# A change to a kernel

A Trainium2 kernel in raw Bass. Each change is traced through the code before it is run; then its result is given, and at the end why.

## The inputs

From the reference program:

~~~python
kernel_name = 'mk_decoder_preln_d1_seqx_r4_6d44ad'
~~~

The reference program's inputs, by name, type and shape:

~~~text
x: float32 [8, 512, 512]
ctx_1024: float32 [8, 64, 256]
mask_BxS2_bf1: bool [8, 64]
L0_attn_Wq: float32 [16, 512, 32]
L0_attn_bq: float32 [16, 32]
L0_attn_Wk: float32 [16, 512, 32]
L0_attn_bk: float32 [16, 32]
L0_attn_Wv: float32 [16, 512, 32]
L0_attn_bv: float32 [16, 32]
L0_attn_Wo: float32 [512, 512]
L0_attn_bo: float32 [512]
L0_xattn_Wq: float32 [512, 2048]
L0_xattn_Wk: float32 [256, 1024]
L0_xattn_Wv: float32 [256, 1024]
L0_xattn_Wo: float32 [2048, 512]
L0_ffn_A: float32 [8, 64, 512]
L0_ffn_Bw: float32 [8, 512, 64]
L0_ffn_Wg: float32 [8, 512]
~~~

## The kernel

This version passes the check below. Parts that the changes do not touch are left out, as marked.

~~~python
import concourse.bass as bass
from concourse import mybir
from concourse.alu_op_type import AluOpType as ALU
from contextlib import ExitStack
F32 = mybir.dt.float32
F32R = mybir.dt.float32r
F16 = mybir.dt.float16
BF16 = mybir.dt.bfloat16
U8 = mybir.dt.uint8
ACT = mybir.ActivationFunctionType
AX = mybir.AxisListType.X
P = 128
B, T, D = 8, 512, 512
TT = T // P
KT = D // P
H, HD = 16, D // 16
QUADS = H * HD // P
HQ = H // QUADS
XH, XG, XD = 16, 8, 128
S = 64
DC = 256
CT = DC // P
E, R = 8, 64
# ... lines 24 to 26 left out
def raw(ap):
    return ap.bitcast(F32)
def product(nc, out, lhs, rhs, start, stop):
    pairs = [(lhs[0], rhs[0]), (lhs[0], rhs[1]), (lhs[1], rhs[0])]
    for n, (a, b) in enumerate(pairs):
        last = nc.tensor.matmul(out, a, b, start=start and n == 0, stop=stop and n == 2)
    return last
def wait_all(engine, *waits):
    values = [v if isinstance(v, int) else engine.snap(v) for _, v in waits]
    for (sem, _), v in zip(waits, values):
        engine.wait_ge(sem, v)
def cross_products(nc, w_group, ctx_t, m_dram, vw_dram, w_self, self_split, x, xn, ident, vw_out, vw_stored):
    HH = XH // XG
    BP = B // 2
    KV = 2 * CT * XD
    COLS = KV + 2 * HH * D
    USES, BANKS = 2 + HH * KT + BP * HH, 6
    assert USES % BANKS == 0
    BS = B * S
    with ExitStack() as ctx:
        def sb(name, shape, dt):
            return ctx.enter_context(nc.sbuf_tensor("c_" + name, shape, dt))
        def sem(name):
            return ctx.enter_context(nc.semaphore("c_" + name))
        c_raw = sb("c_raw", [P, CT, BS], F32)
        c_hi, c_lo = (sb(f"c_{n}", [P, CT, BS], F32R) for n in ("hi", "lo"))
        w_raw = sb("w_raw", [P, 2, COLS], F32)
        w_hi, w_lo = (sb(f"w_{n}", [P, 2, COLS], F32R) for n in ("hi", "lo"))
        kv_hi, kv_lo = (sb(f"kv_{n}", [P, 2, 2, BS], F32R) for n in ("hi", "lo"))
# ... lines 56 to 61 left out
        bank = [ctx.enter_context(nc.psum_tensor(f"c_bank{n}", [P, 512], F32)) for n in range(BANKS)]
# ... lines 63 to 118 left out
        def _(pool):
# ... lines 120 to 136 left out
        def _(act):
# ... lines 138 to 170 left out
            nc.scalar.activation(w_hi[:, 0, KV:], w_raw[:, 0, KV:], ACT.Copy).then_inc(w_hi_ready, 1)
# ... lines 172 to 179 left out
        def _(dve):
            dve.wait_ge(ctx_hi_ready, 1)
            nc.vector.tensor_tensor(c_lo[:, :, :], c_raw[:, :, :], raw(c_hi[:, :, :]), ALU.subtract).then_inc(ctx_lo_ready, 1)
            def split_self(k):
                dve.wait_ge(ws_hi_ready, 2 * k + 2)
                nc.vector.scalar_tensor_tensor(ws_lo[:, k, 0:D], ws_raw[:, k % 2, 0:D], HD ** -0.5, raw(ws_hi[:, k, 0:D]),
                                               ALU.mult, ALU.subtract).then_inc(ws_lo_ready, 1)
                nc.vector.tensor_tensor(ws_lo[:, k, D:], ws_raw[:, k % 2, D:], raw(ws_hi[:, k, D:]), ALU.subtract).then_inc(ws_lo_ready, 1)
            dve.wait_ge(kv0_hi_ready, 1)
            nc.vector.tensor_tensor(w_lo[:, 0, 0:KV], w_raw[:, 0, 0:KV], raw(w_hi[:, 0, 0:KV]), ALU.subtract).then_inc(kv0_lo_ready, 1)
            dve.wait_ge(w_hi_ready, 1)
            nc.vector.tensor_tensor(w_lo[:, 0, KV:], w_raw[:, 0, KV:], raw(w_hi[:, 0, KV:]), ALU.subtract).then_inc(w_lo_ready, 1)
            split_self(0)
            def group(n, par, self_tile=None):
# ... lines 194 to 206 left out
                dve.wait_ge(vw_stored, n * 64 + 64)
                for u in range(3 + HH * KT, USES, 2):
                    bp, h = divmod(u - 2 - HH * KT, HH)
                    dve.wait_ge(bank_full, n * USES + u + 1)
                    nc.vector.tensor_copy(vw_out[:, bp, h, :], bank[u % BANKS][:, :]).then_inc(vw_by_dve, 1)
            with dve.Fori(0, XG // 2 - 1) as i:
# ... lines 213 to 221 left out
            nc.vector.tensor_scalar(var_eps[:, :], moments[:, :, 1], EPS, None, ALU.add).then_inc(var_ready, 1)
            group(XG - 2, 0, 1)
            dve.wait_ge(rstd_ready, 1)
            for t in range(TT):
                nc.vector.tensor_scalar(xn[:, t, :], xn[:, t, :], moments[:, t, 0:1], rstd[:, t:t + 1], ALU.subtract, ALU.mult)
            group(XG - 1, 1, 2)
            split_self(3)
        @block.tensor
        def _(pe):
            pe.wait_ge(ctx_lo_ready, 1)
            def group(n, par, first):
                if first:
# ... lines 234 to 236 left out
                def drained(u):
                    before, m = (u - BANKS, n) if u >= BANKS else (u - BANKS + USES, n - 1)
                    if u < BANKS and first:
                        return
                    if before < 2:
                        pe.wait_ge(kv_lo_ready, m * 2 + before + 1)
                    elif before < 2 + HH * KT:
                        pe.wait_ge((m_by_act, m_by_dve)[before % 2], m * 4 + (before - 2) // 2 + 1)
                    else:
                        pe.wait_ge((vw_by_act, vw_by_dve)[before % 2], m * 4 + (before - 2 - HH * KT) // 2 + 1)
                for kv, kind in enumerate("kv"):
                    drained(kv)
                    for t in range(CT):
                        last = product(nc, bank[kv][:, :], [wslice(w, par, kind)[:, t, :] for w in (w_hi, w_lo)],
                                       [c[:, t, :] for c in (c_hi, c_lo)], t == 0, t == CT - 1)
                    last.then_inc(bank_full, 1)
                pe.wait_ge(kv_lo_ready, n * 2 + 1)
                if first:
                    pe.wait_ge(w_lo_ready, 1)
                for u in range(2, 2 + HH * KT):
                    h, t = divmod(u - 2, KT)
                    drained(u)
                    product(nc, bank[u % BANKS][:, :], [wslice(w, par, "q")[:, h, t * P:(t + 1) * P] for w in (w_hi, w_lo)],
                            [k[:, par, 0, :] for k in (kv_hi, kv_lo)], True, True).then_inc(bank_full, 1)
                pe.wait_ge(kv_lo_ready, n * 2 + 2)
                for u in range(2 + HH * KT, USES):
                    bp, h = divmod(u - 2 - HH * KT, HH)
                    drained(u)
                    product(nc, bank[u % BANKS][:, :], [v[:, par, 1, bp * P:(bp + 1) * P] for v in (kv_hi, kv_lo)],
                            [wslice(w, par, "o")[:, h, :] for w in (w_hi, w_lo)], True, True).then_inc(bank_full, 1)
            group(0, 0, True)
            group(1, 1, False)
# ... lines 269 to 332 stand in the diff
        def pb(name):
            return ctx.enter_context(nc.psum_tensor("a_" + name, [P, 512], F32))
        def sem(name):
            return ctx.enter_context(nc.semaphore("a_" + name))
        w_hi, w_lo = self_split
        bias = sb("bias", [P, 3, QUADS], F32)
        bias_q = sb("bias_q", [P, QUADS], F32)
        bo_all = sb("bo_all", [P, D], F32)
        ident_bf = sb("ident_bf", [P, P], BF16)
        causal = sb("causal", [P, P], F32)
        causal_bf = sb("causal_bf", [P, P], BF16)
        minus_half = sb("minus_half", [P, TT], F32)
        x_res = sb("x_res", [P, TT, D], F32)
        stats = sb("stats", [P, TT, 6], F32)
        moments = sb("moments", [P, TT, 2], F32)
        beat = sb("beat", [P, TT], F32)
        var_eps = sb("var_eps", [P, TT], F32)
        rstd = sb("rstd", [P, TT], F32)
        xt_hi, xt_lo = (sb(f"xt_{n}", [P, KT, T], F32R) for n in ("hi", "lo"))
# ... lines 352 to 370 stand in the diff
        var_ready, rstd_ready, xn_ready = sem("var_ready"), sem("rstd_ready"), sem("xn_ready")
# ... lines 372 to 392 stand in the diff
            half, pair = divmod(u, 2)
# ... lines 394 to 416 stand in the diff
                    sp.dma_start(x1_dram[b, t * P:(t + 1) * P, :], x_res[:, t, :]).then_inc(x1_stored, 16)
            sp.dma_start(bias[:, :, :], bias_self).then_inc(small_loaded, 16)
# ... lines 419 to 439 stand in the diff
            sp.wait_ge(x1_stored, B * TT * 16)
        @block.gpsimd
        def _(pool):
            nc.gpsimd.memset(causal[:, :], 0.0).then_inc(consts_pool, 1)
            nc.gpsimd.memset(minus_half[:, :], -0.5).then_inc(consts_pool, 1)
            pool.wait_ge(consts_pool, 2)
            nc.gpsimd.affine_select(out=causal[:, :], in_=causal[:, :], compare_op=ALU.is_ge, fill=MASKED,
                                    base=0, pattern=[[-1, P]], channel_multiplier=1).then_inc(consts_pool, 1)
            pool.wait_ge(small_loaded, 32)
            def reciprocal_deviation(b):
                pool.wait_ge(var_ready, b)
                nc.gpsimd.tensor_tensor(rstd[:, :], var_eps[:, :], minus_half[:, :], ALU.pow).then_inc(rstd_ready, 1)
# ... lines 452 to 478 stand in the diff
                b, kind, n = use
# ... lines 480 to 534 stand in the diff
            dve.wait_ge(consts_pool, 3)
            nc.vector.tensor_copy(causal_bf[:, :], causal[:, :]).then_inc(consts_ready, 1)
            def ln_stats(b, t):
                dve.wait_ge(x_loaded, b * 16)
                nc.vector.bn_stats(stats[:, t, :], xn[:, t, :]).then_inc(stats_ready, 1)
# ... lines 540 to 543 left out
            def ln_variance(b):
                dve.wait_ge(moments_ready, 2 * TT * b)
                nc.vector.tensor_scalar(var_eps[:, :], moments[:, :, 1], EPS, None, ALU.add).then_inc(var_ready, 1)
            def ln_normalise(b, t):
                dve.wait_ge(rstd_ready, b)
                nc.vector.tensor_scalar(xn[:, t, :], xn[:, t, :], moments[:, t, 0:1], rstd[:, t:t + 1],
                                        ALU.subtract, ALU.mult).then_inc(xn_ready, 1)
            def low_part(use):
                b, kind, n = use
# ... lines 553 to 636 stand in the diff
            def step_of_product(use, k):
                b, kind, n = use
                u, out = NUMBER[use], bank_of(use)
                if k == 0:
                    if kind == "xt" and b:
                        pe.wait_ge(xn_ready, b * TT)
                    if kind == "yt":
                        pe.wait_ge(y_ready, b * GROUPS + (n + 1) * TT)
                    if u > 1 and use not in TAIL_BANK:
                        pe.wait_ge(gemm_drained, drained(USES[u - 2]))
                if kind in ("xt", "yt"):
                    for t in range(TT):
                        last = nc.tensor.transpose(out[:, t * P:(t + 1) * P], (xn if kind == "xt" else y)[:, t, n * P:(n + 1) * P],
                                                   ident[:, :])
                elif kind == "qk":
# ... lines 652 to 658 stand in the diff
                    t, k4 = divmod(k, KT)
                    col, tok = WV + half * D // 2, (pair * 2 + t) * P
                    last = product(nc, out[:, t * D // 2:(t + 1) * D // 2], [xt[:, k4, tok:tok + P] for xt in (xt_hi, xt_lo)],
                                   [w[:, k4, col:col + D // 2] for w in (w_hi, w_lo)], k4 == 0, k4 == KT - 1)
# ... lines 663 to 752 stand in the diff
    HALF = XG // 2
    PAIRS = HS // P
    MW = XG * KT * 2 * S
    assert MW == XG * D and MW == KT * 2 * D
# ... lines 757 to 761 left out
    with ExitStack() as ctx:
        def sb(name, shape, dt):
            return ctx.enter_context(nc.sbuf_tensor("b_" + name, shape, dt))
        def pb(name, shape=(P, 512)):
            return ctx.enter_context(nc.psum_tensor("b_" + name, list(shape), F32))
        def sem(name):
            return ctx.enter_context(nc.semaphore("b_" + name))
        vw_raw = sb("vw_raw", [P, MW], F32)
        m_hi, m_lo = ([sb(f"m{p}_{n}", [P, MW], F32R) for p in range(2)] for n in ("hi", "lo"))
        vw_hi, vw_lo = (sb(f"vw_{n}", [P, MW], F32R) for n in ("hi", "lo"))
        we_hi, we_lo = (sb(f"we_{n}", [P, KT, 2 * D], F32R) for n in ("hi", "lo"))
        wg_raw = sb("wg_raw", [P, KT, E], F32)
        wg = sb("wg", [P, KT, 2, E], F32R)
        ident = sb("ident", [P, P], F32)
# ... lines 776 to 786 left out
        xt2_hi, xt2_lo = (sb(f"xt2_{n}", [P, KT, P], F32R) for n in ("hi", "lo"))
        xt3_hi, xt3_lo = (sb(f"xt3_{n}", [P, KT, P], F32R) for n in ("hi", "lo"))
        row_max = sb("row_max", [P, XH], F32)
# ... lines 790 to 792 left out
        probs = sb("probs", [P, XH, S], F32)
        pt_hi, pt_lo = (sb(f"pt_{n}", [P, PAIRS, P], F32R) for n in ("hi", "lo"))
# ... lines 795 to 805 left out
        ht_hi, ht_lo = (sb(f"ht_{n}", [P, KT, P], F32R) for n in ("hi", "lo"))
        turn = [pb(f"turn{n}") for n in range(3)]
        score = pb("score", (P, 2, 512))
        summed = pb("summed")
        hid, gate = pb("hid"), pb("gate")
# ... lines 811 to 814 left out
        CHUNKS = 4
# ... lines 816 to 830 left out
        pt_full, pt_hi_ready, pt_ready = sem("pt_full"), sem("pt_hi_ready"), sem("pt_ready")
        score_full, masked, max_ready, shifted, exp_ready = sem("score_full"), sem("masked"), sem("max_ready"), sem("shifted"), sem("exp_ready")
        sum_ready, inv_ready, scale_ready, probs_ready = sem("sum_ready"), sem("inv_ready"), sem("scale_ready"), sem("probs_ready")
# ... lines 834 to 857 left out
        def _(sp):
            def load_x1(tile):
                b, t, _ = tile
# ... lines 861 to 865 left out
            def step(b, t, par):
                done, ahead, made_tile = neighbour(b, t, -1), neighbour(b, t, 3), neighbour(b, t, -3)
# ... lines 868 to 882 left out
                if made_tile:
                    _, mt, n = made_tile
# ... lines 885 to 901 left out
        def _(pool):
# ... lines 903 to 916 left out
            def step(b, t, par):
                done, far = neighbour(b, t, -1), neighbour(b, t, 2)
# ... lines 919 to 1257 left out
def build(nc, x, mask, w_group, ctx_t, w_self, bias_self, bo, w_experts, w_gate, out):
    m_dram = nc.dram_tensor("m_dram", [B, P, XG, KT * 2 * S], F32, kind="Internal").ap()
    vw_dram = nc.dram_tensor("vw_dram", [B, P, XG, D], F32, kind="Internal").ap()
    x1_dram = nc.dram_tensor("x1_dram", [B, T, D], F32, kind="Internal").ap()
    with ExitStack() as ctx:
        shared = ctx.enter_context(nc.sbuf_tensor("shared", [P, XG * D], F32))
        vw_stored = ctx.enter_context(nc.semaphore("vw_stored"))
        with ExitStack() as inner:
            self_split = [inner.enter_context(nc.sbuf_tensor(f"w_self_{n}", [P, KT, 4 * D], F32R)) for n in ("hi", "lo")]
            xn = inner.enter_context(nc.sbuf_tensor("xn", [P, TT, D], F32))
            ident = inner.enter_context(nc.sbuf_tensor("ident", [P, P], F32))
# ... lines 1269 to 1279 left out
    heads = [np.asarray(w).transpose(1, 0, 2).reshape(D, H * HD) for w in (L0_attn_Wq, L0_attn_Wk, L0_attn_Wv)]
# ... lines 1281 to 1300 left out
~~~

## The check

Each version is built for the chip and then run in the instruction-level simulator with its race detector on. The run must end, and the outputs must be finite and agree with the reference within bounds. A version can fail by a data race, a semaphore race, a deadlock, NaN or inf, wrong values, a read of memory that it has not written, or a refusal by the build. The simulator fills memory that was never written with NaN and refuses most reads of bytes that still belong to an earlier tile. The race detector takes semaphore waits and drains, with what follows from them, as order. Queue order serves between TensorE's matmuls and transposes, except in the row-tile case below; on another engine it does not order a compute instruction's write after an earlier compute instruction's read, whatever the distance. It also counts as data races, when nothing orders them, two engines on one PSUM bank and 32-partition quadrant, reads included; two matmuls from different row tiles of one tiling mode into one bank and quadrant; and two Pool instructions in which different Q7 cores both read or both write the same 16 partitions, the cores being counted from each operand's start partition. A wait on an engine's compute instruction covers its earlier compute instructions. Most reads of SBUF or PSUM bytes last written under another tensor's name are refused, padding included.

## Change 1, to the kernel above

~~~diff
--- before.py
+++ after.py
@@ -269,64 +269,47 @@
             with pe.Fori(1, XG // 2) as i:
                 group(i * 2, 0, False)
                 group(i * 2 + 1, 1, False)
-def units_of_batch():
-    out = []
-    for q in range(QUADS):
-        for i in range(TT):
-            step = max(1, TT // (i + 1)) if i < 2 else 1
-            step = min(step, HQ)
-            for j in range(0, HQ, step):
-                out.append((q, i, list(range(j, j + step))))
-    return out
+ROUND_TILES = ((0, 1), (2,), (3,))
 STEPS = {"xt": 1, "yt": 1, "qk": KT, "v": 2 * KT, "o": KT}
-TURNED_FROM = [2, 3, 9, 4]
 LENGTH = {"xt": 2, "yt": 2, "qk": 3, "v": 1.5, "o": 3}
-def beside_pairs(uses, pairs, front, length):
-    out, filled = [[] for _ in range(pairs)], []
-    rest = length - sum(LENGTH[kind] * STEPS[kind] for _, kind, _ in uses[:front])
-    done, pair = 0, 0
-    for at, (b, kind, n) in enumerate(uses):
+def beside_rounds(uses, rounds, length):
+    out, done = [[] for _ in range(rounds)], 0
+    for b, kind, n in uses:
         for k in range(STEPS[kind]):
-            if at < front:
-                pair = at
-            else:
-                pair = max(pair, front + int(done / rest * (pairs - front)), filled[at - 2] + 1 if at > 1 else 0)
-                pair = max(pair, TURNED_FROM[n]) if kind == "yt" else pair
-                done += LENGTH[kind]
-            out[pair].append(((b, kind, n), k))
-        filled.append(pair)
+            out[min(rounds - 1, int(done / length * rounds))].append(((b, kind, n), k))
+            done += LENGTH[kind]
     return out
 def self_attention(nc, x, self_split, bias_self, bo, x1_dram, xn, ident, vw_stored, m_dram, m_raw):
-    UNITS = units_of_batch()
-    NU = len(UNITS)
-    PQ = NU // QUADS
-    NP = NU // 2
+    NR = QUADS * len(ROUND_TILES)
     GROUPS = QUADS * TT
     V3 = 3 * HD
     WQ, WK, WV, WO = (n * D for n in range(4))
-    ENDS = [q * TT + i if heads[-1] == HQ - 1 else None for q, i, heads in UNITS]
-    AHEAD = [(0, "xt", k) for k in range(KT)] + [(0, *u) for u in (("qk", 0), ("qk", 1), ("v", 0), ("v", 1), ("qk", 2))]
+    PROB_SLOTS, PART_SLOTS, TURN_SLOTS = 4, 4, 6
+    BEHIND = 2
+    AHEAD = [(0, "xt", k) for k in range(KT)] + [(0, *u) for u in (("qk", 0), ("qk", 1), ("v", 0))]
     def early(b):
-        uses = [(b, *u) for u in (("qk", 3), ("v", 2), ("v", 3), ("qk", 4), ("qk", 5))] + [(b - 1, "yt", 3)] * (b > 0)
-        return uses + [(b, "qk", 6), (b, "qk", 7)] + [(b - 1, "o", 0)] * (b > 0)
+        uses = [(b, "v", 1)] + [(b - 1, "yt", 1)] * (b > 0) + [(b, "qk", 2)] + [(b - 1, "yt", 2)] * (b > 0)
+        uses += [(b, "qk", 3), (b, "v", 2)] + [(b - 1, "yt", 3)] * (b > 0)
+        return uses + [(b, "v", 3), (b, "qk", 4), (b, "qk", 5)] + [(b - 1, "o", 0)] * (b > 0)
     def late(b):
-        uses = [(b + 1, "xt", 0)] * (b + 1 < B)
+        uses = [(b, "qk", 6), (b, "qk", 7)] + [(b + 1, "xt", 0)] * (b + 1 < B)
         for t in range(1, TT):
             uses += [(b - 1, "o", t)] * (b > 0) + [(b + 1, "xt", t)] * (b + 1 < B)
-        uses += [(b + 1, "qk", 0), (b + 1, "qk", 1)] * (b + 1 < B) + [(b, "yt", 0), (b, "yt", 1)]
-        return uses + [(b + 1, "v", 0), (b + 1, "v", 1), (b + 1, "qk", 2)] * (b + 1 < B) + [(b, "yt", 2)]
-    LAST = [(B - 1, "yt", 3)] + [(B - 1, "o", t) for t in range(TT)]
+        return uses + [(b + 1, "qk", 0), (b + 1, "qk", 1), (b + 1, "v", 0)] * (b + 1 < B) + [(b, "yt", 0)]
+    LAST = [(B - 1, "yt", n) for n in range(1, QUADS)] + [(B - 1, "o", t) for t in range(TT)]
     def length(uses):
         return sum(LENGTH[kind] * STEPS[kind] for _, kind, _ in uses)
-    BESIDE = [steps for b in range(B) for steps in (*beside_pairs(early(b), NP // 2, 1, length(early(1))),
-                                                    *beside_pairs(late(b), NP // 2, 0, length(late(1))))]
+    BESIDE = [steps for b in range(B) for steps in (*beside_rounds(early(b), NR // 2, length(early(1))),
+                                                    *beside_rounds(late(b), NR // 2, length(late(1))))]
     USES = AHEAD + [use for b in range(B) for use in early(b) + late(b)] + LAST
     NUMBER = {use: u for u, use in enumerate(USES)}
     FILLED = [[use for use, k in steps if k == STEPS[use[1]] - 1] for steps in BESIDE]
-    def pairs_filling(use):
-        return [g for g, uses in enumerate(FILLED) if use in uses][0]
+    def round_filling(use):
+        return [r for r, uses in enumerate(FILLED) if use in uses][0]
+    X_RES_AT = [round_filling((b - 1, "o", TT - 1)) + 2 if b else 1 for b in range(B)]
     for b in range(B):
-        assert all(pairs_filling((b, "v", n)) >= b * NP + 1 for n in (2, 3))
+        assert all(round_filling((b, "v", n)) >= b * NR + BEHIND for n in (2, 3))
+        assert all(round_filling((b, "qk", 2 * q + 1)) < b * NR + q * len(ROUND_TILES) for q in range(1, QUADS))
     with ExitStack() as ctx:
         def sb(name, shape, dt):
             return ctx.enter_context(nc.sbuf_tensor("a_" + name, shape, dt))
@@ -352,19 +335,18 @@
         yt_hi, yt_lo = (sb(f"yt_{n}", [P, QUADS, T], F32R) for n in ("hi", "lo"))
         qk = [sb(f"qk{n}", [P, 4, T], F32R) for n in range(2)]
         Q_LO, Q_HI, K_HI, K_LO = range(4)
-        stack = [sb(f"stack{n}", [3 * HD, 2, HQ, T], F32R) for n in range(2)]
         v_rest = sb("v_rest", [P, 2, D], F32)
         v = sb("v", [P, TT, H, 3, HD], BF16)
         neg_max = sb("neg_max", [P, GROUPS * HQ], F32)
         sums = sb("sums", [P, GROUPS * HQ], F32)
-        probs = sb("probs", [P, 2, T], F32)
-        pt_hi, pt_lo = (sb(f"pt_{n}", [P, 4, T], F16) for n in ("hi", "lo"))
+        probs = sb("probs", [P, PROB_SLOTS, 2 * T], F32)
+        parts = m_raw.bitcast(F16).rearrange("p (n t) -> p n t", n=PART_SLOTS)
+        turned = sb("turned", [P, TURN_SLOTS, 4 * TT, P], F16)
         y_sum = sb("y_sum", [P, 2, P], F32)
         y_rec = sb("y_rec", [P, 2, HQ], F32)
         y = sb("y", [P, TT, D], F32)
         gemm = [pb(f"gemm{n}") for n in range(2)]
-        score = [pb(f"score{n}") for n in range(2)]
-        turned = [pb(f"turned{n}") for n in range(2)]
+        score = ctx.enter_context(nc.psum_tensor("a_score", [P, HQ, 512], F32))
         out_y = [pb(f"out_y{n}") for n in range(2)]
         small_loaded, consts_pool, consts_ready = sem("small_loaded"), sem("consts_pool"), sem("consts_ready")
         x_loaded, x_res_loaded, x_res_ready = sem("x_loaded"), sem("x_res_loaded"), sem("x_res_ready")
@@ -372,21 +354,19 @@
         gemm_full, gemm_drained = sem("gemm_full"), sem("gemm_drained")
         xt_hi_ready = sem("xt_hi_ready")
         qk_hi_ready = sem("qk_hi_ready")
-        stacked = [sem(f"stacked{n}") for n in range(2)]
         v1_ready, v2_ready, v_ready = sem("v1_ready"), sem("v2_ready"), sem("v_ready")
         score_full, max_ready, probs_ready = sem("score_full"), sem("max_ready"), sem("probs_ready")
-        turned_full, pt_hi_ready, pt_ready = sem("turned_full"), sem("pt_hi_ready"), sem("pt_ready")
-        y_full, y_summed, y_ready = sem("y_full"), sem("y_summed"), sem("y_ready")
+        hi_by_act, hi_by_dve, parts_ready = sem("hi_by_act"), sem("hi_by_dve"), sem("parts_ready")
+        turned_landed = [sem(f"turned{n}_landed") for n in range(TURN_SLOTS)]
+        weighed, y_summed, y_ready = sem("weighed"), sem("y_summed"), sem("y_ready")
         yt_hi_ready = sem("yt_hi_ready")
         x1_stored = sem("x1_stored")
         stats_ready, moments_ready = sem("stats_ready"), sem("moments_ready")
         m_loaded = sem("m_loaded")
         block = ctx.enter_context(nc.Block())
-        TAIL_BANK = {LAST[0]: turned[0], LAST[3]: score[0], LAST[4]: score[1]}
-        for t in range(2):
-            TAIL_BANK[LAST[1 + t]] = gemm[(NUMBER[B - 1, "yt", 2] + 1 + t) % 2]
+        TAIL_BANK = {use: score[:, 2 * (n // 2) + n % 2, :] for n, use in enumerate(LAST[-TT:])}
         def bank_of(use):
-            return TAIL_BANK[use] if use in TAIL_BANK else gemm[NUMBER[use] % 2]
+            return TAIL_BANK[use] if use in TAIL_BANK else gemm[NUMBER[use] % 2][:, :]
         def drained(use):
             return NUMBER[use] + 1
         def values(u, part):
@@ -394,23 +374,34 @@
             return v[:, pair * 2:pair * 2 + 2, half * H // 2:(half + 1) * H // 2, part, :]
         def rest(u):
             return v_rest[:, u % 2, :].rearrange("p (t h d) -> p t h d", t=2, d=HD)
-        def pair_units(g):
-            return (2 * g, 2 * g + 1) if 0 <= g < B * NP else ()
-        STACK_DMAS = 16 * 3 * HQ
+        def tiles_of(r):
+            return ROUND_TILES[r % len(ROUND_TILES)]
+        def quad_of(r):
+            return r // len(ROUND_TILES) % QUADS
+        def is_round(r):
+            return 0 <= r < B * NR
+        def columns_of(r):
+            return sum((i + 1) * P for i in tiles_of(r))
+        def group_of(r, i):
+            return quad_of(r) * TT + i
+        def units_of(r):
+            return (2 * r, 2 * r + 1) if is_round(r) else ()
+        def part(u, lo):
+            cols = 2 * columns_of(u // 2)
+            return parts[:, u % PART_SLOTS, lo * cols:(lo + 1) * cols]
+        def landed(u):
+            return (u // TURN_SLOTS + 1) * 16
         @block.sync
         def _(sp):
             def load_x(b):
                 sp.dma_start(xn[:, :, :], x[b].rearrange("(t p) c -> p t c", p=P)).then_inc(x_loaded, 16)
-            def stack_quad(b, q):
-                sp.wait_ge(gemm_drained, drained((b, "qk", 2 * q + 1)))
-                if b * QUADS + q > 1:
-                    sp.wait_ge(score_full, b * NU + (q - 1) * PQ)
-                st = stack[q % 2]
-                for j in range(HQ):
-                    rows = slice(j * HD, (j + 1) * HD)
-                    for r, (of_q, of_k) in enumerate([(Q_HI, K_HI), (Q_HI, K_LO), (Q_LO, K_HI)]):
-                        sp.dma_start(raw(st[r * HD:(r + 1) * HD, :, j, :]),
-                                     raw(qk[q % 2][rows, of_q:of_k + 1:of_k - of_q, :])).then_inc(stacked[q % 2], 16)
+            def turn_parts(u):
+                sp.wait_ge(parts_ready, u + 1)
+                if u >= TURN_SLOTS:
+                    sp.wait_ge(weighed, u - TURN_SLOTS + 1)
+                cols = 4 * columns_of(u // 2)
+                sp.dma_start_transpose(turned[:, u % TURN_SLOTS, 0:cols // P, :],
+                                       parts[:, u % PART_SLOTS, 0:cols]).then_inc(turned_landed[u % TURN_SLOTS], 16)
             def store_x1(b, tiles):
                 for t in tiles:
                     sp.wait_ge(gemm_drained, drained((b, "o", t)))
@@ -419,21 +410,23 @@
             sp.dma_start(bo_all[:, :], bo.to_broadcast([P, D])).then_inc(small_loaded, 16)
             sp.wait_ge(gemm_drained, drained((0, "xt", KT - 1)))
             load_x(1)
-            stack_quad(0, 0)
-            for b in range(B):
-                stack_quad(b, 1)
-                stack_quad(b, 2)
-                stack_quad(b, 3)
-                if b:
-                    store_x1(b - 1, range(TT))
-                    sp.wait_ge(x1_stored, b * TT * 16)
-                sp.dma_start(x_res[:, :, :], x[b].rearrange("(t p) c -> p t c", p=P)).then_inc(x_res_loaded, 16)
-                if b + 2 < B:
-                    sp.wait_ge(gemm_drained, drained((b + 1, "xt", KT - 1)))
-                    load_x(b + 2)
-                if b + 1 < B:
-                    stack_quad(b + 1, 0)
+            for r in range(B * NR + 1):
+                for u in units_of(r - 1):
+                    turn_parts(u)
+                for use in FILLED[r - 1] if r else []:
+                    if use[1] == "o":
+                        store_x1(use[0], [use[2]])
+                    if use[1:] == ("xt", KT - 1) and use[0] + 1 < B:
+                        sp.wait_ge(gemm_drained, drained(use))
+                        load_x(use[0] + 1)
+                if r in X_RES_AT:
+                    b = X_RES_AT.index(r)
+                    if b:
+                        sp.wait_ge(x1_stored, b * TT * 16)
+                    sp.dma_start(x_res[:, :, :], x[b].rearrange("(t p) c -> p t c", p=P)).then_inc(x_res_loaded, 16)
             sp.wait_ge(vw_stored, XG * 64 + 64)
+            for u in range(2 * B * NR - PART_SLOTS, 2 * B * NR):
+                sp.wait_ge(turned_landed[u % TURN_SLOTS], landed(u))
             sp.dma_start(m_raw, m_dram[0].rearrange("p g m -> p (g m)")).then_inc(m_loaded, 16)
             store_x1(B - 1, range(TT))
             sp.wait_ge(m_loaded, 16)
@@ -452,27 +445,34 @@
             def values_third(b, u):
                 pool.wait_ge(v2_ready, b * 4 + u + 1)
                 nc.gpsimd.tensor_tensor(values(u, 2), rest(u), values(u, 1), ALU.subtract).then_inc(v_ready, 1)
+            def parts_lo(u):
+                pool.wait_ge((hi_by_act, hi_by_dve)[u % 2], u // 2 + 1)
+                nc.gpsimd.tensor_tensor(part(u, 1), probs[:, u % PROB_SLOTS, 0:2 * columns_of(u // 2)], part(u, 0),
+                                        ALU.subtract).then_inc(parts_ready, 1)
+            def divided(r, i):
+                b, q, g = r // NR, quad_of(r), group_of(r, i)
+                pool.wait_ge(y_summed, b * GROUPS + g + 1)
+                nc.gpsimd.tensor_tensor(y[:, i, q * P:(q + 1) * P].rearrange("p (h d) -> p h d", h=HQ),
+                                        y_sum[:, g % 2, :].rearrange("p (h d) -> p h d", h=HQ),
+                                        y_rec[:, g % 2, :].unsqueeze(2).to_broadcast([P, HQ, HD]),
+                                        ALU.mult).then_inc(y_ready, 1)
             values_third(0, 0)
-            values_third(0, 1)
-            for b in range(B):
-                for g in range(GROUPS):
-                    q, i = divmod(g, TT)
-                    pool.wait_ge(y_summed, b * GROUPS + g + 1)
-                    nc.gpsimd.tensor_tensor(y[:, i, q * P:(q + 1) * P].rearrange("p (h d) -> p h d", h=HQ),
-                                            y_sum[:, g % 2, :].rearrange("p (h d) -> p h d", h=HQ),
-                                            y_rec[:, g % 2, :].unsqueeze(2).to_broadcast([P, HQ, HD]),
-                                            ALU.mult).then_inc(y_ready, 1)
-                    if g == 1:
-                        values_third(b, 2)
-                        values_third(b, 3)
-                    if g == 2 and b + 1 < B:
-                        reciprocal_deviation(b + 1)
-                    if g == 3 * TT:
-                        pool.wait_ge(x_res_loaded, b * 16 + 16)
-                        nc.gpsimd.tensor_tensor(x_res[:, :, :], x_res[:, :, :], bo_all[:, :].unsqueeze(1).to_broadcast([P, TT, D]),
-                                                ALU.add).then_inc(x_res_ready, 1)
-                    if g in (3 * TT + 1, 3 * TT + 2) and b + 1 < B:
-                        values_third(b + 1, g - 3 * TT - 1)
+            for r in range(B * NR + BEHIND + 1):
+                b, at = divmod(r, NR)
+                for u in units_of(r - 1):
+                    parts_lo(u)
+                if is_round(r - BEHIND - 1):
+                    for i in tiles_of(r - BEHIND - 1):
+                        divided(r - BEHIND - 1, i)
+                for use in FILLED[r - 1] if 0 < r <= B * NR else []:
+                    if use[1] == "v":
+                        values_third(use[0], use[2])
+                if at == 4 and b + 1 < B:
+                    reciprocal_deviation(b + 1)
+                for n, t in [(n, t) for n in range(B) for t in range(TT)]:
+                    if r == X_RES_AT[n] + 1 + t:
+                        pool.wait_ge(x_res_loaded, n * 16 + 16)
+                        nc.gpsimd.tensor_tensor(x_res[:, t, :], x_res[:, t, :], bo_all[:, :], ALU.add).then_inc(x_res_ready, 1)
         @block.scalar
         def _(act):
             def high_part(use):
@@ -480,55 +480,58 @@
                 bank = bank_of(use)
                 act.wait_ge(gemm_full, NUMBER[use] + 1)
                 if kind == "xt":
-                    nc.scalar.activation(xt_hi[:, n, :], bank[:, :], ACT.Copy).then_inc(xt_hi_ready, 1)
+                    nc.scalar.activation(xt_hi[:, n, :], bank, ACT.Copy).then_inc(xt_hi_ready, 1)
                 elif kind == "yt":
-                    nc.scalar.activation(yt_hi[:, n, :], bank[:, :], ACT.Identity, bias=bias[:, 2, n:n + 1]).then_inc(yt_hi_ready, 1)
+                    nc.scalar.activation(yt_hi[:, n, :], bank, ACT.Identity, bias=bias[:, 2, n:n + 1]).then_inc(yt_hi_ready, 1)
                 elif kind == "qk":
                     q, part = divmod(n, 2)
-                    if part == 0 and b * 2 + q // 2:
-                        act.wait_ge(stacked[q % 2], (b * 2 + q // 2) * STACK_DMAS)
-                    nc.scalar.activation(qk[q % 2][:, (Q_HI, K_HI)[part], :], bank[:, :], ACT.Identity,
+                    if b * QUADS + q > 1:
+                        act.wait_ge(score_full, 2 * len(ROUND_TILES) * (b * QUADS + q - 1))
+                    nc.scalar.activation(qk[q % 2][:, (Q_HI, K_HI)[part], :], bank, ACT.Identity,
                                          bias=bias_q[:, q:q + 1] if part == 0 else bias[:, 1, q:q + 1]).then_inc(qk_hi_ready, 1)
                 elif kind == "v":
-                    nc.scalar.activation(values(n, 0), bank[:, :].rearrange("p (t h d) -> p t h d", t=2, d=HD),
+                    nc.scalar.activation(values(n, 0), bank.rearrange("p (t h d) -> p t h d", t=2, d=HD),
                                          ACT.Copy).then_inc(v1_ready, 1)
             def values_second(use):
                 act.wait_ge(gemm_drained, drained(use))
                 nc.scalar.activation(values(use[2], 1), rest(use[2]), ACT.Copy).then_inc(v2_ready, 1)
-            def exps(s):
-                q, i, heads = UNITS[s % NU]
-                width = (i + 1) * P
-                act.wait_ge(max_ready, s + 1)
-                for k, j in enumerate(heads):
-                    c = (q * TT + i) * HQ + j
-                    ins = nc.scalar.activation(probs[:, s % 2, k * width:(k + 1) * width],
-                                               score[s % 2][:, k * width:(k + 1) * width], ACT.Exp,
-                                               bias=neg_max[:, c:c + 1], accum_out=sums[:, c:c + 1])
+            def exps(u):
+                r, half = divmod(u, 2)
+                act.wait_ge(max_ready, u + 1)
+                if u >= PROB_SLOTS:
+                    act.wait_ge(parts_ready, u - PROB_SLOTS + 1)
+                for k in range(2):
+                    j, at = 2 * half + k, 0
+                    for i in tiles_of(r):
+                        width, c = (i + 1) * P, group_of(r, i) * HQ + j
+                        to = k * columns_of(r) + at
+                        ins = nc.scalar.activation(probs[:, u % PROB_SLOTS, to:to + width], score[:, j, at:at + width], ACT.Exp,
+                                                   bias=neg_max[:, c:c + 1], accum_out=sums[:, c:c + 1])
+                        at += width
                 ins.then_inc(probs_ready, 1)
-            def probs_hi(s):
-                q, i, heads = UNITS[s % NU]
-                width = (i + 1) * P * len(heads)
-                act.wait_ge(turned_full, s + 1)
-                nc.scalar.activation(pt_hi[:, s % 4, 0:width], turned[s % 2][:, 0:width], ACT.Copy).then_inc(pt_hi_ready, 1)
+            def parts_hi(u):
+                act.wait_ge(probs_ready, u + 1)
+                if u >= PART_SLOTS:
+                    act.wait_ge(turned_landed[(u - PART_SLOTS) % TURN_SLOTS], landed(u - PART_SLOTS))
+                nc.scalar.activation(part(u, 0), probs[:, u % PROB_SLOTS, 0:2 * columns_of(u // 2)], ACT.Copy).then_inc(hi_by_act, 1)
             for use in AHEAD:
                 if use[1:] == ("qk", 0):
                     act.wait_ge(consts_ready, 3)
                 high_part(use)
                 if use[1] == "v":
                     values_second(use)
-            for s in pair_units(0):
-                exps(s)
-            for g in range(B * NP):
-                for s in pair_units(g):
-                    probs_hi(s)
-                for use in FILLED[g - 1] if g else []:
+            act.wait_ge(vw_stored, XG * 64 + 64)
+            for r in range(B * NR):
+                for u in units_of(r):
+                    exps(u)
+                parts_hi(2 * r)
+                for use in FILLED[r - 1] if r else []:
                     if use[1] == "v":
                         values_second(use)
-                for s in pair_units(g + 1):
-                    exps(s)
-                for use in FILLED[g]:
+                for use in FILLED[r]:
                     high_part(use)
-            high_part(LAST[0])
+            for use in LAST[:QUADS - 1]:
+                high_part(use)
         @block.vector
         def _(dve):
             nc.vector.tensor_copy(ident_bf[:, :], ident[:, :]).then_inc(consts_ready, 1)
@@ -553,84 +556,88 @@
                 bank = bank_of(use)
                 if kind == "xt":
                     dve.wait_ge(xt_hi_ready, b * KT + n + 1)
-                    ins = nc.vector.tensor_tensor(xt_lo[:, n, :], bank[:, :], raw(xt_hi[:, n, :]), ALU.subtract)
+                    ins = nc.vector.tensor_tensor(xt_lo[:, n, :], bank, raw(xt_hi[:, n, :]), ALU.subtract)
                 elif kind == "yt":
                     dve.wait_ge(yt_hi_ready, b * QUADS + n + 1)
-                    ins = nc.vector.scalar_tensor_tensor(yt_lo[:, n, :], bank[:, :], bias[:, 2, n:n + 1], raw(yt_hi[:, n, :]),
+                    ins = nc.vector.scalar_tensor_tensor(yt_lo[:, n, :], bank, bias[:, 2, n:n + 1], raw(yt_hi[:, n, :]),
                                                          ALU.add, ALU.subtract)
                 elif kind == "qk":
                     q, part = divmod(n, 2)
                     dve.wait_ge(qk_hi_ready, (b * QUADS + q) * 2 + part + 1)
-                    ins = nc.vector.scalar_tensor_tensor(qk[q % 2][:, (Q_LO, K_LO)[part], :], bank[:, :],
+                    ins = nc.vector.scalar_tensor_tensor(qk[q % 2][:, (Q_LO, K_LO)[part], :], bank,
                                                          bias_q[:, q:q + 1] if part == 0 else bias[:, 1, q:q + 1],
                                                          raw(qk[q % 2][:, (Q_HI, K_HI)[part], :]), ALU.add, ALU.subtract)
                 elif kind == "v":
                     dve.wait_ge(v1_ready, b * 4 + n + 1)
                     if b * 4 + n > 1:
                         dve.wait_ge(v_ready, b * 4 + n - 1)
-                    ins = nc.vector.tensor_tensor(rest(n), bank[:, :].rearrange("p (t h d) -> p t h d", t=2, d=HD),
+                    ins = nc.vector.tensor_tensor(rest(n), bank.rearrange("p (t h d) -> p t h d", t=2, d=HD),
                                                   values(n, 0), ALU.subtract)
                 else:
-                    if n == 0:
-                        dve.wait_ge(x_res_ready, b + 1)
+                    dve.wait_ge(x_res_ready, b * TT + n + 1)
                     dve.wait_ge(gemm_full, NUMBER[use] + 1)
-                    ins = nc.vector.tensor_tensor(x_res[:, n, :], bank[:, :], x_res[:, n, :], ALU.add)
+                    ins = nc.vector.tensor_tensor(x_res[:, n, :], bank, x_res[:, n, :], ALU.add)
                 ins.then_inc(gemm_drained, 1)
-            def row_max(s):
-                q, i, heads = UNITS[s % NU]
-                width, k = (i + 1) * P, len(heads)
-                c = (q * TT + i) * HQ + heads[0]
-                dve.wait_ge(score_full, s + 1)
-                nc.vector.tensor_reduce(neg_max[:, c:c + k], score[s % 2][:, 0:k * width].rearrange("p (h s) -> p h s", h=k),
-                                        AX, ALU.max, negate=True).then_inc(max_ready, 1)
-            def probs_lo(s):
-                q, i, heads = UNITS[s % NU]
-                width = (i + 1) * P * len(heads)
-                dve.wait_ge(pt_hi_ready, s + 1)
-                nc.vector.tensor_tensor(pt_lo[:, s % 4, 0:width], turned[s % 2][:, 0:width], pt_hi[:, s % 4, 0:width],
-                                        ALU.subtract).then_inc(pt_ready, 1)
-            def outputs(s):
-                b, g = s // NU, ENDS[s % NU]
-                if g is None:
-                    return
-                dve.wait_ge(y_full, b * GROUPS + g + 1)
-                if b * GROUPS + g > 1:
-                    dve.wait_ge(y_ready, b * GROUPS + g - 1)
-                nc.vector.reciprocal(y_rec[:, g % 2, :], sums[:, g * HQ:(g + 1) * HQ])
-                nc.vector.tensor_reduce(y_sum[:, g % 2, :].rearrange("p (h d) -> p h d", h=HQ),
-                                        out_y[g % 2][:, 0:HQ * V3].rearrange("p (h k d) -> p h d k", h=HQ, k=3),
-                                        AX, ALU.add).then_inc(y_summed, 1)
+            def row_max(u):
+                r, half = divmod(u, 2)
+                dve.wait_ge(score_full, u + 1)
+                at = 0
+                for i in tiles_of(r):
+                    width, c = (i + 1) * P, group_of(r, i) * HQ + 2 * half
+                    ins = nc.vector.tensor_reduce(neg_max[:, c:c + 2], score[:, 2 * half:2 * half + 2, at:at + width],
+                                                  AX, ALU.max, negate=True)
+                    at += width
+                ins.then_inc(max_ready, 1)
+            def parts_hi(u):
+                dve.wait_ge(probs_ready, u + 1)
+                if u >= PART_SLOTS:
+                    dve.wait_ge(turned_landed[(u - PART_SLOTS) % TURN_SLOTS], landed(u - PART_SLOTS))
+                nc.vector.tensor_copy(part(u, 0), probs[:, u % PROB_SLOTS, 0:2 * columns_of(u // 2)]).then_inc(hi_by_dve, 1)
+            def outputs(r):
+                b = r // NR
+                dve.wait_ge(weighed, 2 * r + 2)
+                for i in tiles_of(r):
+                    g = group_of(r, i)
+                    if b * GROUPS + g > 1:
+                        dve.wait_ge(y_ready, b * GROUPS + g - 1)
+                    nc.vector.reciprocal(y_rec[:, g % 2, :], sums[:, g * HQ:(g + 1) * HQ])
+                    nc.vector.tensor_reduce(y_sum[:, g % 2, :].rearrange("p (h d) -> p h d", h=HQ),
+                                            out_y[g % 2][:, 0:HQ * V3].rearrange("p (h k d) -> p h d k", h=HQ, k=3),
+                                            AX, ALU.add).then_inc(y_summed, 1)
             for use in AHEAD:
                 if use[1:] == ("qk", 0):
                     dve.wait_ge(small_loaded, 32)
                     nc.vector.tensor_scalar(bias_q[:, :], bias[:, 0, :], HD ** -0.5, None, ALU.mult).then_inc(consts_ready, 1)
                     dve.wait_ge(consts_ready, 3)
                 low_part(use)
-            for s in pair_units(0):
-                row_max(s)
-            for g in range(B * NP):
-                b, at = divmod(g, NP)
-                for s in pair_units(g - 2):
-                    outputs(s)
-                for s in pair_units(g + 1):
-                    row_max(s)
-                for s in pair_units(g):
-                    probs_lo(s)
-                for use in FILLED[g]:
+            dve.wait_ge(vw_stored, XG * 64 + 64)
+            for r in range(B * NR):
+                b, at = divmod(r, NR)
+                if r:
+                    parts_hi(2 * r - 1)
+                for u in units_of(r):
+                    row_max(u)
+                if is_round(r - BEHIND - 1):
+                    outputs(r - BEHIND - 1)
+                for use in FILLED[r]:
                     low_part(use)
                 if b + 1 < B:
                     if at < TT:
                         ln_stats(b + 1, at)
                     if 1 <= at <= TT:
                         ln_moments(b + 1, at - 1)
-                    if at == TT + 1:
+                    if at == TT:
                         ln_variance(b + 1)
-                    if NP // 2 - TT <= at < NP // 2:
-                        ln_normalise(b + 1, at - (NP // 2 - TT))
-            for g in (B * NP - 2, B * NP - 1):
-                for s in pair_units(g):
-                    outputs(s)
-            for use in LAST:
+                    if at in (5, 6):
+                        ln_normalise(b + 1, 2 * (at - 5))
+                        ln_normalise(b + 1, 2 * (at - 5) + 1)
+            parts_hi(2 * B * NR - 1)
+            outputs(B * NR - BEHIND - 1)
+            for use in LAST[:2]:
+                low_part(use)
+            outputs(B * NR - 2)
+            outputs(B * NR - 1)
+            for use in LAST[2:]:
                 low_part(use)
         @block.tensor
         def _(pe):
@@ -652,7 +659,7 @@
                     if n == 0:
                         pe.wait_ge(gemm_drained, drained((b, "xt", k)))
                     col = (WQ, WK)[n % 2] + n // 2 * P
-                    last = product(nc, out[:, :], [w[:, k, col:col + P] for w in (w_hi, w_lo)],
+                    last = product(nc, out, [w[:, k, col:col + P] for w in (w_hi, w_lo)],
                                    [xt[:, k, :] for xt in (xt_hi, xt_lo)], k == 0, k == KT - 1)
                 elif kind == "v":
                     half, pair = divmod(n, 2)
@@ -663,90 +670,84 @@
                 else:
                     if n == 0 or use in LAST:
                         pe.wait_ge(gemm_drained, drained((b, "yt", k)))
-                    last = product(nc, out[:, :], [yt[:, k, n * P:(n + 1) * P] for yt in (yt_hi, yt_lo)],
+                    last = product(nc, out, [yt[:, k, n * P:(n + 1) * P] for yt in (yt_hi, yt_lo)],
                                    [w[:, k, WO:WO + D] for w in (w_hi, w_lo)], k == 0, k == KT - 1)
                 if k == STEPS[kind] - 1:
                     last.then_inc(gemm_full, 1)
             def whole_product(use):
                 for k in range(STEPS[use[1]]):
                     step_of_product(use, k)
-            def scores(s):
-                b, n = divmod(s, NU)
-                q, i, heads = UNITS[n]
-                if n % PQ == 0:
-                    pe.wait_ge(stacked[q % 2], (b * 2 + q // 2 + 1) * STACK_DMAS)
-                if s > 1:
-                    pe.wait_ge(probs_ready, s - 1)
-                width = (i + 1) * P
-                st = stack[q % 2]
-                for k, j in enumerate(heads):
-                    at = k * width
-                    nc.tensor.matmul(score[s % 2][:, at:at + width], st[:, 0, j, i * P:(i + 1) * P], st[:, 1, j, 0:width],
-                                     start=k == 0, stop=False)
-            def mask(s):
-                q, i, heads = UNITS[s % NU]
-                width = (i + 1) * P
-                for k in range(len(heads)):
-                    at = k * width
-                    last = nc.tensor.matmul(score[s % 2][:, at + i * P:at + width], ident_bf[:, :], causal_bf[:, :],
-                                            start=False, stop=k == len(heads) - 1)
-                last.then_inc(score_full, 1)
-            def turn(s):
-                q, i, heads = UNITS[s % NU]
-                pe.wait_ge(probs_ready, s + 1)
-                if s > 1:
-                    pe.wait_ge(pt_ready, s - 1)
-                for c in range((i + 1) * len(heads)):
-                    last = nc.tensor.transpose(turned[s % 2][:, c * P:(c + 1) * P], probs[:, s % 2, c * P:(c + 1) * P],
-                                               ident[:, :])
-                last.then_inc(turned_full, 1)
-            def weigh(s):
-                b, n = divmod(s, NU)
-                q, i, heads = UNITS[n]
-                g = q * TT + i
-                pe.wait_ge(pt_ready, s + 1)
-                if heads[0] == 0:
-                    if b * GROUPS + g > 1:
-                        pe.wait_ge(y_summed, b * GROUPS + g - 1)
-                    if q % 2 == 0 and i % 2 == 0:
-                        pe.wait_ge(v_ready, b * 4 + q + i // 2 + 1)
-                for k, j in enumerate(heads):
+            def scores(r):
+                b, q = r // NR, quad_of(r)
+                if r % len(ROUND_TILES) == 0:
+                    pe.wait_ge(gemm_drained, drained((b, "qk", 2 * q + 1)))
+                if r:
+                    pe.wait_ge(probs_ready, 2 * r)
+                for n, (of_q, of_k) in enumerate([(Q_HI, K_HI), (Q_HI, K_LO), (Q_LO, K_HI)]):
+                    at = 0
+                    for i in tiles_of(r):
+                        width = (i + 1) * P
+                        for j in range(HQ):
+                            rows = slice(j * HD, (j + 1) * HD)
+                            nc.tensor.matmul(score[:, j, at:at + width], qk[q % 2][rows, of_q, i * P:(i + 1) * P],
+                                             qk[q % 2][rows, of_k, 0:width], start=n == 0 and at == 0, stop=False)
+                        at += width
+            def mask(r):
+                for j in range(HQ):
+                    at = 0
+                    for i in tiles_of(r):
+                        last = nc.tensor.matmul(score[:, j, at + i * P:at + (i + 1) * P], ident_bf[:, :], causal_bf[:, :],
+                                                start=False, stop=i == tiles_of(r)[-1])
+                        at += (i + 1) * P
+                    if j % 2:
+                        last.then_inc(score_full, 1)
+            def weigh(u):
+                r, half = divmod(u, 2)
+                b, q = r // NR, quad_of(r)
+                pe.wait_ge(turned_landed[u % TURN_SLOTS], landed(u))
+                if half == 0:
+                    g = b * GROUPS + group_of(r, tiles_of(r)[-1])
+                    if g > 1:
+                        pe.wait_ge(y_summed, g - 1)
+                    if q % 2 == 0:
+                        pe.wait_ge(v_ready, b * 4 + q + tiles_of(r)[-1] // 2 + 1)
+                blocks = columns_of(r) // P
+                for k in range(2):
+                    j, first = 2 * half + k, 0
                     at = j * V3
-                    for t in range(i + 1):
-                        c = (k * (i + 1) + t) * P
-                        val = v[:, t, q * HQ + j, :, :].rearrange("p k d -> p (k d)")
-                        nc.tensor.matmul(out_y[g % 2][:, at:at + V3], pt_hi[:, s % 4, c:c + P], val,
-                                         start=t == 0, stop=False)
-                        last = nc.tensor.matmul(out_y[g % 2][:, at:at + 2 * HD], pt_lo[:, s % 4, c:c + P], val[:, 0:2 * HD],
-                                                start=False, stop=t == i)
-                if ENDS[n] is not None:
-                    last.then_inc(y_full, 1)
+                    for i in tiles_of(r):
+                        g = group_of(r, i)
+                        for t in range(i + 1):
+                            hi, lo = (turned[:, u % TURN_SLOTS, (2 * n + k) * blocks + first + t, :] for n in range(2))
+                            val = v[:, t, q * HQ + j, :, :].rearrange("p k d -> p (k d)")
+                            nc.tensor.matmul(out_y[g % 2][:, at:at + V3], hi, val, start=t == 0, stop=False)
+                            last = nc.tensor.matmul(out_y[g % 2][:, at:at + 2 * HD], lo, val[:, 0:2 * HD],
+                                                    start=False, stop=t == i)
+                        first += i + 1
+                last.then_inc(weighed, 1)
             for use in AHEAD:
                 whole_product(use)
             pe.wait_ge(consts_ready, 3)
-            for s in pair_units(0):
-                scores(s)
-            for s in pair_units(0):
-                mask(s)
-            for g in range(B * NP):
-                for s in pair_units(g):
-                    turn(s)
-                for s in pair_units(g + 1):
-                    scores(s)
-                for s in pair_units(g + 1):
-                    mask(s)
-                for step in BESIDE[g]:
+            for r in range(B * NR):
+                scores(r)
+                mask(r)
+                for step in BESIDE[r]:
                     step_of_product(*step)
-                for s in pair_units(g - 1):
-                    weigh(s)
-            for s in pair_units(B * NP - 1):
-                weigh(s)
-            pe.wait_ge(gemm_drained, drained((B - 1, "yt", 2)))
-            for use in LAST[1:]:
+                for u in units_of(r - BEHIND):
+                    weigh(u)
+            whole_product(LAST[0])
+            for u in units_of(B * NR - 2):
+                weigh(u)
+            whole_product(LAST[1])
+            pe.wait_ge(probs_ready, 2 * B * NR)
+            pe.wait_ge(gemm_drained, drained(LAST[1]))
+            for use in LAST[QUADS - 1:]:
                 for k in range(KT - 1):
                     step_of_product(use, k)
-            whole_product(LAST[0])
-            for use in LAST[1:]:
+            for u in units_of(B * NR - 1):
+                weigh(u)
+            whole_product(LAST[2])
+            for use in LAST[QUADS - 1:]:
                 step_of_product(use, KT - 1)
 def cross_attention_and_experts(nc, x1_dram, m_raw, m_dram, vw_dram, mask, w_experts, w_gate, out):
     HS = XH * S
~~~

### Trace

1. The diff in order, without judgement.
 - Scheduling helpers: units and pairs become rounds `((0,1),(2,),(3,))`; `beside_rounds` places gemm steps; `X_RES_AT` and the `qk` assert are new.
 - Buffers: `stack`, `pt_hi` and `pt_lo` go. `probs` gets 4 slots of 1024 fp32, `parts` is an F16 view of `m_raw`, `turned` becomes SBUF F16, and `score` covers four banks.
 - Semaphores: `stacked`, `turned_full`, `pt_*` and `y_full` go. `hi_by_act`, `hi_by_dve`, `parts_ready`, six `turned_landed` and `weighed` come.
 - SP: transposing DMAs per unit, with x1, x and x_res traffic driven by `FILLED`.
 - Pool: `parts_lo`, `divided`, and `x_res` bias per tile.
 - ACT and DVE: new `exps`, `parts_hi`, `row_max`, `outputs`; the `o` drain waits `b * TT + n + 1`.
 - PE: scores in row tiles of 32, masks, `weigh` from `turned`, and a new tail.

2. Constants. HD=32, QUADS=4, HQ=4, KT=TT=4, B=8. NR=4*3=12 and B*NR=96. Columns per round are 384, 384 and 512.

3. Space and operands. PSUM: gemm 2, score 4, out_y 2, which is 8 banks. SBUF removes 32768+8192 B and adds 24576+12288 B, so it shrinks. `m_raw` holds 4096 fp32, or 8192 fp16, in four slots of 2048; the largest use is 4*512=2048. The transpose is 2-byte, issued from SP, with SBUF as destination, as the Trainium skill's DMA page requires. It is the only transposing stream printed here.

4. Do the row-tiled scores collide? Head j reads rows 32j..32j+31 and writes only `score[:, j, ...]`, bank j, so different row tiles take different banks. `start=n == 0 and at == 0` clears bank j once; tile 1 at column 128 finds clear bits and overwrites. The PSUM page of the Trainium skill gives that behaviour. Masks use all 128 rows, another tiling mode, after the scores in queue order.

5. Score hand-over. Round r waits `probs_ready >= 2r`. `score_full` rises after heads 1 and 3; `row_max(2r)` then reads banks 0,1 while PE may write banks 2,3. ACT reads a half only after `max_ready >= u+1`. No bank is shared at one time.

6. Slots of probs, parts and turned. For u=4, `exps` waits `parts_ready >= 1`, and `parts_hi` waits unit 0's landed count 16. For u=6, SP waits `weighed >= 1` and reuses slot 0, whose next full count is 32. Each slot has its own semaphore. At the end, SP waits for landings 188..191 before `m_raw` is loaded. Before the first `parts_hi`, ACT and DVE wait `vw_stored`. These close.

7. Placement of early steps. `length(early(1))` is 8*12+3*2=102, or 17 per round. For b>0 the last steps fall at: v1 10.5 (round 0), qk2 23 (1), qk3 37 (2), v2 50.5 (2), yt3 52 (3), v3 64.5 (3), qk4 75 (4), qk5 87 (5), o0 99 (5). For b=0: qk3 33 (1), v2 46.5 (2), v3 58.5 (3), qk4 69 (4), qk5 81 (4). The asserts hold: v2 and v3 are at 2 or later, qk3 is before 3, qk5 before 6.

8. Placement of late steps. `length(late(1))` = 24 + 2 + 3*14 + 24 + 12 + 2 = 106. Can ACT block on a score of a later round? For (1,"qk",0), G=4 and the wait is `score_full >= 18`, rounds 0..8. In late(0) its last step has done=41, int(41/106*6)=2, hence round 8, and `scores(8)` precedes `BESIDE[8]`. It just fits. qk6 lies in rounds 6 and up and needs rounds 0..5.

9. Reuse of v and out_y. Batch b-1's last weigh is in PE round 12b+1; v2 of batch b fills at 12b+2, so the overwrite follows through `gemm_full`. `weigh` waits `y_summed >= g-1` with the round's last group, which frees both out_y banks for the pair (0,1).

10. LayerNorm. Stats at rounds 0..3, moments 1..4, variance 4, Pool's power at 4, normalise at 5 and 6. xt0 of the next batch starts at done=24, round 7, or later. The waits close.

11. Now x_res. `X_RES_AT[b] = round_filling((b - 1, "o", TT - 1)) + 2`. For b=1, o3 starts at 54 and its last step is at 63: int(63/106*6)=3, round 12+6+3=21, so X_RES_AT=23 and Pool adds the bias at rounds 24, 25, 26, 27. All are in the loop.

12. The last batch. `late(7)` has no xt, so its order is qk6, qk7, o1, o2, o3, yt0. o3 starts at 48 and its last step is at 57: int(57/106*6)=int(3.23)=3. The round is 84+6+3=93 and `X_RES_AT[7]` = 95. SP's loop is `range(B * NR + 1)`, 0..96, so x_res for batch 7 is loaded at r=95.

13. Does Pool reach all four tiles? Its condition is `r == X_RES_AT[n] + 1 + t`, giving 96, 97, 98 and 99 for t=0..3. Its loop is `range(B * NR + BEHIND + 1)` = range(99), 0..98. The instruction for t=3 is never emitted. No other printed line increments `x_res_ready`; batches 0..6 give 28 and batch 7 gives 3, in all 31.

14. Who needs the thirty-second? `low_part((7, "o", 3))`, the last of `LAST`, executes `dve.wait_ge(x_res_ready, b * TT + n + 1)` = 28+3+1 = 32. DVE never passes it, so its `gemm_drained` increment is missing and SP's `store_x1(B - 1, range(TT))` stops at tile 3.

15. The rest of the tail, for an earlier fault. `LAST` is yt1, yt2, yt3, o0..o3. The o products go to score banks 0..3 after `probs_ready >= 192`; yt3's whole product precedes the final o steps, so `gemm_full` rises in USES order. `divided` runs to round 95 at r=98, which feeds yt3. Nothing blocks or races before the missing increment.

16. Weighing. The row tiles, slot reuse and early/late placement close on named waits. The missing Pool instruction is fixed when the program is generated and holds on every schedule: one wait asks for 32 where the total is 31. The forecast is a hang in the tail of self-attention, with DVE on `x_res_ready` and SP behind it.

Verdict before the run: it deadlocks (chance of passing: 4 in 100).

### Result

The version deadlocked.

~~~text
DeadlockException: Deadlock detected!
simulate(): machine quiescent with 5 timeline(s) still parked — deadlock:
  The program has branches, so an instruction said to be still to come may never run.
  Core 0: DVE is stuck at I-5983 (EventSemaphore, just before kernel.py:579): a_x_res_ready (Sem134) is 31 and must be >= 32. Everything found on this core that adds to it has run; PL I-2453 (TensorTensor, kernel.py:475) is the last in program order.
  Core 0: PE is stuck at I-13566 (EventSemaphore, just before kernel.py:1167): barrier_Pool_Activation_PE_DVE_SP_release (Sem97) is 0 and must be >= 1. PL I-13573 (EventSemaphore, just before kernel.py:941) would add 4, but comes 1 instruction after I-13572, where PL is stuck; 1 more instruction would add to it.
  Core 0: ACT is stuck at I-13564 (EventSemaphore, just before kernel.py:967): barrier_Pool_Activation_PE_DVE_SP_release (Sem97) is 0 and must be >= 1. PL I-13573 (EventSemaphore, just before kernel.py:941) would add 4, but comes 1 instruction after I-13572, where PL is stuck; 1 more instruction would add to it.
  Core 0: PL is stuck at I-13572 (EventSemaphore, just before kernel.py:941): barrier_Pool_Activation_PE_DVE_SP_gather (Sem96) is 2 and must be >= 4. SP I-13569 (Drain, just before kernel.py:862) would add 1, but comes 3 instructions after I-1662, where SP is stuck; 5 more instructions would add to it.
  Core 0: SP is stuck at I-1662 (DMACopy, kernel.py:408): a_gemm_drained (Sem139) is 191 and must be >= 192. DVE I-5984 (TensorTensor, kernel.py:579) would add 1, but comes 1 instruction after I-5983, where DVE is stuck.
~~~

## Trying a fix

Step 13 found this fault: Pool's `range(B * NR + BEHIND + 1)` omits round 99. DVE therefore holds `a_x_res_ready` at 31 and needs 32, while SP holds `a_gemm_drained` at 191 and needs 192. The repair extends Pool's loop to the last `X_RES_AT` addition.

~~~diff
--- before.py
+++ after.py
@@ -458,5 +458,5 @@
                                         ALU.mult).then_inc(y_ready, 1)
             values_third(0, 0)
-            for r in range(B * NR + BEHIND + 1):
+            for r in range(max(B * NR + BEHIND, X_RES_AT[-1] + TT) + 1):
                 b, at = divmod(r, NR)
                 for u in units_of(r - 1):
~~~

The bound becomes max(98, 99) + 1 = 100, so round 99 emits only the addition for tile 3: `units_of`, `is_round`, the `FILLED` guard and `b + 1 < B` silence the rest. The count reaches 32, DVE drains the last product and SP stores it. SP already loads that tile at 95. No memory or semaphore is added. What remains is a hidden fault in the final store, cross-attention or the value comparison, none of which the deadlocked run completed. Chance of passing: 88 in 100.

The patched version passed the check.

The run confirms that one more Pool trip supplies the missing bias add, and that the rest of the tail and the later stages pass the check; the patched version was not run on a chip. In the failed run DVE and SP only waited on the two counts: Pool's missing add kept `a_x_res_ready` at 31, and the drain that DVE could not reach kept `a_gemm_drained` at 191. The patch cures the fault: the program now emits an instruction it lacked. It gives up no overlap and no part of the change. Emitting the remaining add after Pool's loop would be another place to mend.

## Why change 1 failed

A wait for more than all the increments that the program contains never ends. The rule follows from the code; a chip would hang too, and the Trainium skill's page on debugging hangs lists unsatisfiable semaphore waits as a cause. Before the change, Pool made one `x_res` addition per batch at `g == 3 * TT`, inside its group loop, so no computed round could place it past the loop's end.

The trace in hindsight. Steps 12 to 14 decided it, and they hold: the round computed for the last batch, the loop's end, then the total against the largest wait. Step 10 rested partly on the left-out body of `ln_moments`. The failing run had already come to the last gemm drain, which supports step 15's reading that nothing earlier blocks. The patched version's pass supports the closings on row-tiled scores, slot reuse and placement in the simulator only.

To carry over. When work is moved to computed rounds, evaluate the latest round for the last batch, where absent next-batch uses can shift the placement. Compare it with the end of each engine's loop, and total the increments against the largest wait.
